# A change to a kernel

A Trainium2 kernel in raw Bass. Each change is traced through the code before it is run; then its result is given, and at the end why.

## The inputs

The reference program's inputs, by name, type and shape:

~~~text
L0_attn_x: float32 [8, 512, 128]
L0_attn_q_proj_weight: float32 [128, 128]
L0_attn_k_proj_weight: float32 [128, 128]
L0_attn_v_proj_weight: float32 [128, 128]
L0_attn_o_proj_weight: float32 [128, 128]
L0_ffn_router_w: float32 [64, 128]
L0_ffn_e_bias: float32 [64]
L0_ffn_Wg: float32 [64, 128, 64]
L0_ffn_Wu: float32 [64, 128, 64]
L0_ffn_Wd: float32 [64, 64, 128]
L0_ffn_SWg: float32 [128, 128]
L0_ffn_SWu: float32 [128, 128]
L0_ffn_SWd: float32 [128, 128]
~~~

## The kernel

This version passes the check below. Parts that the changes do not touch are left out, as marked.

~~~python
import math
from contextlib import ExitStack
import concourse.bass as bass
from concourse import mybir
F32 = mybir.dt.float32
F32R = mybir.dt.float32r
BF16 = mybir.dt.bfloat16
ALU = mybir.AluOpType
ACT = mybir.ActivationFunctionType
AX_X = mybir.AxisListType.X
P = 128
B, S, D = 8, 512, 128
NH, C = 16, 8
NT = S // P
E, I = 64, 64
PAIRS = E * I // P
SHARED = 0
UNITS = PAIRS + 1
NG = 8
GE = E // NG
TK_STEPS = 20
CONSTS = 5
TOPG = 4
ROUTE_SCALE = 2.5
EPS = 1e-5
HG = 4
GROUPS = NH // HG
RING = 8
STACK_PAIRS = NH // 2
RING_PAIRS = RING // 2
SPLIT_BY_DVE = 3
CHUNKS = 9
PARTS = 3
MAX_PARTS = 2
QK_ROWS = PARTS * PARTS * C
STACK = 96
VW = C + 1
VPAD = NH * VW + 32 - VW
BIG = 3.0e38
FOUND = 1.0e38
HEAD_COLS = 1280
KB_AT = (0, 512, 1024, 896)
ST_PARTS = ((0,), (1, 3), (2,))
MX_PARTS = ((0, 1), (2,), (3,))
HEAD = {'mx': (0.1, 0.43, 0.75), 'st': (0.15, 0.222, 0.7), 'mask': 0.82}
PACKED_HEAD = {'mx': (0.1, 0.28, 0.75), 'st': (0.179, 0.2, 0.6), 'mask': 0.92}
GROUP = {'mn': (-0.22, 0.14), 'mT': 0.42, 'pv': 0.05, 'ot': 0.67, 'on': 0.99}
PACKED_GROUP = {'mn': (-0.22, 0.19), 'mT': 0.42, 'pv': 0.1, 'ot': 0.57, 'on': 1.19}
TAIL = {'attT': 0.45, 'oproj': 1.1, 'ln': (1.25, 1.25, 1.35), 'x1': (2.05, 2.35, 2.65, 2.95), 'x1T': 3.5, 'router': 4.4, 'tk': 4.4, 'coefT': 0.6}
PACKED_TAIL = {'attT': 0.9, 'oproj': 1.437, 'ln': (1.7, 1.7, 1.8), 'x1': (2.641, 2.641, 2.641, 2.641), 'x1T': 3.553, 'router': 4.091, 'tk': 4.091, 'coefT': 0.8}
MOE_EVEN = {'u': 0.513, 'a': 0.25, 'b': 0.763, 'd': 2.813, 'h': 1.6}
MOE_ODD = {'u': 0.65, 'a': 0.15, 'b': 0.658, 'd': 2.95, 'h': 0.9, 'hi': 1.9, 'lo': 2.0}
FINISH = {'fin': 1.95, 'finT': 2.45, 'ln': (2.45, 2.5, 2.75), 'finx': (3.3, 3.6, 3.9, 4.2)}
def attention_places(max_at, st_at, pace, proj_at, stack_at, tail_at, tk_pace, head, group, tail):
    out = [(proj_at - 3.4, "ld", 0), (proj_at, "q", 0), (proj_at + 1, "k", 0), (proj_at + 2, "v", 0),
           (tail_at - 4, "ldtok", 0)]
    for step in range(2):
        out += [(proj_at + 0.5 + 0.4 * step, "qsplit", step), (proj_at + 1.5 + 0.4 * step, "ksplit", step)]
    for g in range(GROUPS):
        last = HG * (g + 1) * pace
        out += [(max_at + last + group["mT"] * pace, "mT", g)]
        out += [(st_at + last + group[kind] * pace, kind, g) for kind in ("pv", "ot", "on")]
        out += [(max_at + last + off * pace, "mn", MAX_PARTS * g + step) for step, off in enumerate(group["mn"])]
    for j in range(STACK_PAIRS):
        at = stack_at[j] if j < RING_PAIRS else st_at + 2 * (j - RING_PAIRS + 1) * pace + stack_at[RING_PAIRS]
        out.append((at, "rs", j))
    for h in range(NH):
        out += [(max_at + (h + off) * pace, "mx", 3 * h + part) for part, off in enumerate(head["mx"])]
        out += [(st_at + (h + off) * pace, "st", 3 * h + part) for part, off in enumerate(head["st"])]
        out.append((st_at + (h + head["mask"]) * pace, "mask", h))
    out += [(tail_at + tail[kind], kind, 0) for kind in ("attT", "oproj", "x1T", "router")]
    out += [(tail_at + at, "x1", t) for t, at in enumerate(tail["x1"])]
    out += [(tail_at + at, "ln", step) for step, at in enumerate(tail["ln"])]
    out += [(tail_at + tail["tk"] + tk_pace * step, "tk", step) for step in range(TK_STEPS)]
    coef_at = tail_at + tail["tk"] + tk_pace * TK_STEPS + tail["coefT"]
    out.append((coef_at, "coefT", 0))
    out += [(max(moe_place("h", UNITS + 2 * j - 3) - UNITS, coef_at) + 0.1, "c", j) for j in range(2)]
    return out
def moe_place(kind, u):
    return u + (MOE_ODD if u % 2 else MOE_EVEN)[kind]
STEADY_ARGS = (-55.75, -46.0, 2, -64.5, (-59.15, -52.9, -49.4, -47.4, 0.3), -10.25, 0.27)
PACKED_ARGS = ((5.5, 10.496, 1.05, -3.25, (2.6, 4.3, 7.839, 10.9, 0.55), 27.773, 0.094), (22.25, 27.5, 1.1, 13.708, (22.25, 24.5, 26.1, 28.35, 0.05), 56.25, 0.22))
STEADY = attention_places(*STEADY_ARGS, HEAD, GROUP, TAIL)
PACKED = {n: attention_places(*args, PACKED_HEAD, PACKED_GROUP, PACKED_TAIL) for n, args in enumerate(PACKED_ARGS)}
BEYOND = 3.558
WEIGHT_LOADS = (-5.881, -4.25, -0.25, 2.9, 5.15, 6.8, 8.95, 12.296, 15.45)
WEIGHT_SPLITS = (-0.861, 2.046, 5.9, 6.7, 9.03, 9.15, 9.249, 15.9, 15.949)
def split_down(u):
    return u % 2 == 1
def moe_places():
    out = []
    for u in range(UNITS):
        if split_down(u):
            out += [(moe_place("hi", u), "hi", u), (moe_place("lo", u), "lo", u)]
        out += [(u, "g", u)] + [(moe_place(kind, u), kind, u) for kind in ("u", "a", "b", "d")]
        if u != SHARED:
            out.append((moe_place("h", u), "h", u))
    for j in range(2, PAIRS // 2):
        out.append((moe_place("h", 2 * j - 2) + 0.05, "c", j))
    out += [(UNITS + FINISH[kind], kind, 0) for kind in ("fin", "finT")]
    out += [(UNITS + at, "finx", t) for t, at in enumerate(FINISH["finx"])]
    out += [(UNITS + at, "ln", 3 + step) for step, at in enumerate(FINISH["ln"])]
    return out
def order(first_step, last_step, batches):
    out = []
    for n in batches:
        for at, kind, i in STEADY:
            if first_step <= math.floor(n + max((at - BEYOND) / UNITS, -2)) <= last_step:
                out.append((n * UNITS + at, kind, n, i))
        if first_step <= n <= last_step:
            out += [(n * UNITS + at, kind, n, i) for at, kind, i in moe_places()]
    return [(kind, n, i) for _, kind, n, i in sorted(out, key=lambda x: x[0])]
def prologue_order():
    here = set(order(-2, -1, range(B)))
    out = [(at, kind, n, i) for n in PACKED for at, kind, i in PACKED[n] if (kind, n, i) in here]
    assert len(out) == len(here)
    out += [(at, "wld", 0, j) for j, at in enumerate(WEIGHT_LOADS)]
    out += [(at, "chunk", 0, j) for j, at in enumerate(WEIGHT_SPLITS)]
    return [(kind, n, i) for _, kind, n, i in sorted(out, key=lambda x: x[0])]
FILL = dict(mx=1, st=1, tk=1)
FILL_BEFORE, FILL_START = 8, 24
BANK_SM = ("q", "k", "v", "mx", "mT")
BANK_O = ("pv", "ot", "attT", "oproj", "x1T", "router", "coefT", "finT")
LN = ("oproj", "finT")
class Segment:
    def __init__(self, tasks):
        self.tasks = tasks
        self.numbers = {}
        for kinds in (BANK_SM, BANK_O, LN, ("q", "k")) + tuple((k,) for k in {t[0] for t in tasks}):
            here = [t for t in tasks if t[0] in kinds]
            self.numbers[kinds] = {t: n + 1 for n, t in enumerate(here)}
    def nth(self, kinds, task):
        return self.numbers.get(kinds, {}).get(task, 0)
    def last(self, kinds, task):
        here = [t for t in self.tasks[:self.tasks.index(task)] if t[0] in kinds]
        return here[-1] if here else None
    def total(self, kinds):
        return len(self.numbers.get(kinds, {}))
def build(nc, x, xT, wqT, wkT, wvT, woT, rwT, bias, Wg, Wu, Wd, SWgu, SWd, ident, causal, out):
    x_tok = x.rearrange("(b t p) d -> b p t d", t=NT, p=P)
    out_tok = out.rearrange("(b t p) d -> b p t d", t=NT, p=P)
    q_rows_dram = nc.dram_tensor("q_rows_dram", [2, PARTS, PARTS, C, NH, S], BF16).ap()
    k_rows_dram = nc.dram_tensor("k_rows_dram", [2, PARTS, PARTS, C, NH, S], BF16).ap()
    coef_dram = nc.dram_tensor("coef_dram", [2, E, S], F32).ap()
    ALL = Segment(prologue_order() + order(0, B - 1, range(B)))
    with ExitStack() as ctx:
        def sb(name, shape, dt=F32):
            return ctx.enter_context(nc.sbuf_tensor(name, shape, dt))
        def bank(name):
            return ctx.enter_context(nc.psum_tensor(name, [P, 512], F32))
        def sem(name):
            return ctx.enter_context(nc.semaphore(name))
# ... lines 153 to 176 left out
        probs = sb("probs", [P, HG, HEAD_COLS])
# ... lines 178 to 205 left out
        hid = sb("hid", [P, 3, S])
        hid_hi, hid_lo = sb("hid_hi", [P, S], F32R), sb("hid_lo", [P, S], F32R)
        coef_b = sb("coef_b", [P, 2, 2, S])
        out_sb = sb("out_sb", [P, NT, D])
        acc, pg, pu, ob = bank("acc"), bank("pg"), bank("pu"), bank("ob")
        sm_bank = bank("sm0"), bank("sm1")
        st_bank = bank("st0"), bank("st1")
# ... lines 213 to 215 left out
        ob_full, ob_free = sem("ob_full"), sem("ob_free")
# ... lines 217 to 220 left out
        maxparts_done = sem("maxparts_done")
        maxrows_in = [sem(f"maxrows_in{g}") for g in range(GROUPS)]
        st_full, exp_done = sem("st_full"), sem("exp_done")
        probs_ready = sem("probs_ready")
        var_done, rstd_done = sem("var_done"), sem("rstd_done")
        x1hi_done, coef_done = sem("x1hi_done"), sem("coef_done")
        coef_stored = sem("coef_stored")
        c_in = [sem(f"c_in{j}") for j in range(2)]
        g_full, u_full, d_full = sem("g_full"), sem("u_full"), sem("d_full")
        tanh_done, a_done, b_done = sem("tanh_done"), sem("a_done"), sem("b_done")
        h_done = sem("h_done")
        hidhi_done = sem("hidhi_done")
        low_done = sem("low_done")
        acc_free = sem("acc_free")
        out_ready, out_stored = sem("out_ready"), sem("out_stored")
        dve_step = sem("dve_step")
        wq_in, wkv_in = sem("wq_in"), sem("wkv_in")
        w_in = sem("w_in")
        id_in = sem("id_in")
        split_in = [sem(f"split_in{j}") for j in range(5)]
        hi_done = sem("hi_done")
        lo_done = sem("lo_done")
        waiting_free = sem("waiting_free")
        zero_done = sem("zero_done")
        filler_done = sem("filler_done")
        const_done = sem("const_done")
        wide, narrow = E * I // 2, E * I // 4
        waiting = probs[:, :, :].rearrange("p h c -> p (h c)")
        coef_flat = coef_b[:, :, :, :].rearrange("p a j t -> p (a j t)")
        chunks = [(SWgu, sgu_hi[:, :], sgu_lo[:, :], hid[:, 0, 0:2 * P], 0),
                  (Wg[:, 0:wide], wg_hi[:, 0:wide], wg_lo[:, 0:wide], waiting[:, 0:wide], 1),
                  (Wu[:, 0:wide], wu_hi[:, 0:wide], wu_lo[:, 0:wide], waiting[:, wide:2 * wide], 2)]
        for src, hi, lo, parts in ((Wg, wg_hi, wg_lo, (2, 3)), (Wu, wu_hi, wu_lo, (2, 3)), (Wd, wd_hi, wd_lo, (0, 1))):
            for part in parts:
                cols, half = slice(part * narrow, (part + 1) * narrow), part % 2
# ... lines 256 to 258 left out
        small = [(wo_sb, woT), (rw_sb, rwT), (bias_sb, bias.unsqueeze(0).to_broadcast([P, E])),
                 (sd_sb, SWd), (wd_sb, Wd[:, PAIRS // 2 * D:])]
        block = ctx.enter_context(nc.Block())
        def after(eng, seg, s, kinds, task, per=1):
            n = seg.nth(kinds, task)
            if n:
                eng.wait_ge(s, n * per)
        def bank_free(eng, seg, s, kinds, task, banks=1):
            n = seg.nth(kinds, task) - banks
            if n > 0:
                eng.wait_ge(s, n)
        def sm_of(seg, task):
            return sm_bank[seg.nth(BANK_SM, task) % 2]
        def for_dve(task):
            return task in (("lo", B - 1, UNITS - 2), ("h", B - 1, UNITS - 1))
        def group_nth(seg, kind, n, g):
            return sum(t[0] == kind and t[2] == g and t[1] <= n for t in seg.tasks)
        def ring_nth(seg, n, j):
            return sum(t[0] == "rs" and t[2] % RING_PAIRS == j % RING_PAIRS and (t[1], t[2]) <= (n, j)
                       for t in seg.tasks)
        @block.sync
        def _(sp):
            sp.dma_start(wq_sb[:, :], wqT).then_inc(wq_in, 16)
            def store_part(kind, par, p):
                dst = q_rows_dram[par, p] if kind == "q" else k_rows_dram[par, :, p]
                sp.dma_start(dst.rearrange("o c h t -> (c h) o t"),
                             qk_parts[:, kind == "k", p, :].unsqueeze(1).to_broadcast([P, PARTS, S]))\
                    .then_inc(parts_stored, 16)
            def tasks(seg):
                for kind, n, i in seg.tasks:
# ... lines 289 to 307 left out
                    if kind == "q" and n == 0:
                        sp.dma_start(id_sb[:, :], ident).then_inc(id_in, 16)
                        sp.dma_start(hid[:, 1, :], causal).then_inc(id_in, 16)
                    if kind == "rs" and (n, i) == (0, 1):
                        for dst, src in small:
# ... lines 313 to 326 left out
                    if kind == "rs":
                        after(sp, seg, parts_stored, ("q", "k"), ("k", n, 0), 16 * PARTS)
                        before = (n, i - RING_PAIRS) if i >= RING_PAIRS else (n - 1, i + STACK_PAIRS - RING_PAIRS)
                        after(sp, seg, st_full, ("st",), ("st", before[0], 3 * 2 * (before[1] + 1) - 1))
                        hs, j = slice(2 * i, 2 * i + 2), i % RING_PAIRS
                        for stack, dram in ((q_stack, q_rows_dram), (k_stack, k_rows_dram)):
                            sp.dma_start(stack[0:QK_ROWS, 2 * j:2 * j + 2, :],
                                         dram[par, :, :, :, hs].rearrange("a b c h t -> (a b c) h t"))\
                                .then_inc(stacked[j], 16)
                    if kind == "mT":
                        after(sp, seg, sm_free, BANK_SM, (kind, n, i))
                        dst = q_stack[QK_ROWS:QK_ROWS + MAX_PARTS, HG * i % RING:HG * i % RING + HG, :]
                        sp.dma_start(dst.rearrange("p h (t q) -> p (h t) q", q=P), max_rows[:, :])\
                            .then_inc(maxrows_in[i], 16)
                    if kind == "coefT":
                        after(sp, seg, ob_free, BANK_O, task)
                        sp.dma_start(coef_dram[par], coef_T[:, :]).then_inc(coef_stored, 16)
                    if kind == "c":
                        after(sp, seg, coef_stored, ("coefT",), ("coefT", n, 0), 16)
                        before = ("h", n, 2 * i - 2) if i >= 2 else ("h", n - 1, UNITS - 3 + 2 * i)
                        after(sp, seg, h_done, ("h",), before)
                        src = coef_dram[par, 4 * i:4 * i + 4].rearrange("(e j) t -> e (j t)", e=2)
                        sp.dma_start(coef_b[:, i % 2, :, :].rearrange("p j t -> p (j t)"),
                                     src.unsqueeze(0).to_broadcast([I, 2, 2 * S])).then_inc(c_in[i % 2], 16)
                    if kind == "finx" and i == NT - 1:
                        after(sp, seg, out_ready, ("finx",), (kind, n, i))
                        sp.dma_start(out_tok[n], out_sb[:, :, :]).then_inc(out_stored, 16)
            tasks(ALL)
            sp.wait_ge(out_stored, 16 * B)
        @block.tensor
        def _(pe):
# ... lines 358 to 360 left out
            def fill(many):
                for _ in range(many):
                    pe.matmul(acc[:, :], filler[:, 0:P], filler[:, :], start=True, stop=True)
            def split_products(psum, hi, lo, par):
                pe.matmul(psum[:, :], hi, x1_hi[:, par, :], start=True, stop=False)
                pe.matmul(psum[:, :], hi, x1_lo[:, par, :], start=False, stop=False)
                return pe.matmul(psum[:, :], lo, x1_hi[:, par, :], start=False, stop=True)
            def tasks(seg):
                before = None
                for kind, n, i in seg.tasks:
# ... lines 371 to 424 left out
                    if kind == "pv":
                        after(pe, seg, probs_ready, ("mask",), ("mask", n, HG * i + HG - 1))
                        after(pe, seg, sm_free, BANK_SM, ("v", n, 0))
                        for kb in range(NT):
                            wide = S - kb * P
                            for j in range(HG):
                                c0 = (HG * i + j) * VW
                                mm = pe.matmul(ob[32 * j:32 * j + 32, kb * P:S], v_sb[:, par, kb, c0:c0 + 32],
                                               probs[:, j, KB_AT[kb]:KB_AT[kb] + wide],
                                               start=(kb == 0), stop=(kb == NT - 1))
                        mm.then_inc(ob_full, 1)
                    if kind == "ot" or kind == "attT" or kind == "x1T" or kind == "finT":
                        if kind == "x1T":
# ... lines 438 to 440 left out
                        for t in range(NT):
                            src = {"ot": ev[:, t * P:(t + 1) * P], "attT": att[:, t, :],
                                   "x1T": x1[:, par, t, :], "finT": ev[:, t * P:(t + 1) * P]}[kind]
                            mm = pe.transpose(ob[:, t * P:(t + 1) * P], src, id_sb[:, :])
                        mm.then_inc(ob_full, 1)
                    if kind == "oproj" or kind == "router":
                        lhs, rhs, wide = (ev, wo_sb, D) if kind == "oproj" else (x1T, rw_sb, E)
                        for t in range(NT):
                            mm = pe.matmul(ob[:, t * wide:(t + 1) * wide], lhs[:, t * P:(t + 1) * P], rhs[:, :],
                                           start=True, stop=True)
                        mm.then_inc(ob_full, 1)
                    if kind == "coefT":
                        after(pe, seg, coef_done, ("coefT",), task)
                        for t in range(NT):
                            mm = pe.transpose(ob[0:E, t * P:(t + 1) * P], chosen[:, t, :], id_sb[:, :])
                        mm.then_inc(ob_full, 1)
                    if kind == "g":
                        bank_free(pe, seg, a_done, ("g",), task)
                        after(pe, seg, ob_free, BANK_O, ("x1T", n, 0))
                        w = slice((i - 1) * P, i * P)
                        hi, lo = (sgu_hi[:, 0:P], sgu_lo[:, 0:P]) if i == SHARED else (wg_hi[:, w], wg_lo[:, w])
                        split_products(pg, hi, lo, par).then_inc(g_full, 1)
                    if kind == "u":
                        bank_free(pe, seg, b_done, ("u",), task)
                        w = slice((i - 1) * P, i * P)
                        hi, lo = (sgu_hi[:, P:2 * P], sgu_lo[:, P:2 * P]) if i == SHARED else (wu_hi[:, w], wu_lo[:, w])
                        split_products(pu, hi, lo, par).then_inc(u_full, 1)
                    if kind == "d":
                        if i == SHARED:
                            after(pe, seg, acc_free, ("fin",), ("fin", n - 1, 0))
                        first, last = i == 0, i == UNITS - 1
                        if split_down(i):
                            w = slice(i // 2 * D, (i // 2 + 1) * D)
                            after(pe, seg, low_done, ("lo",), ("lo", n, i))
                            pe.matmul(acc[:, :], wd_hi[:, w], hid_hi[:, :], start=first, stop=False)
                            pe.matmul(acc[:, :], wd_hi[:, w], hid_lo[:, :], start=False, stop=False)
                            pe.matmul(acc[:, :], wd_lo[:, w], hid_hi[:, :], start=False, stop=last)\
                                .then_inc(d_full, 1)
                        else:
                            w = sd_sb[:, :] if i == SHARED else wd_sb[:, (i // 2 - 1) * D:i // 2 * D]
                            if i == SHARED:
                                after(pe, seg, b_done, ("b",), ("b", n, i))
                            else:
                                after(pe, seg, h_done, ("h",), ("h", n, i))
                            pe.matmul(acc[:, :], w, hid[:, i % 3, :], start=first, stop=last).then_inc(d_full, 1)
            pe.wait_ge(filler_done, 1)
            fill(FILL_BEFORE)
            tasks(ALL)
        @block.scalar
        def _(act):
            def tasks(seg):
                for kind, n, i in seg.tasks:
                    task = (kind, n, i)
                    par = n % 2
                    if kind == "chunk":
                        _, hi, _, place, at = chunks[i]
                        act.wait_ge(split_in[at], 16 * sum(c[4] == at for c in chunks[:i + 1]))
                        act.activation(hi, place, ACT.Copy).then_inc(hi_done, 1)
                    if kind in ("q", "k"):
                        after(act, seg, sm_full, BANK_SM, task)
                        after(act, seg, parts_stored, ("q", "k"), ("k", n - 1, 0), 16 * PARTS)
                        act.activation(qk_parts[:, kind == "k", 0, :], sm_of(seg, task)[:, :], ACT.Copy)\
                            .then_inc(part1_done, 1)
                    if kind == "st":
                        h, part = divmod(i, 3)
                        after(act, seg, st_full, ("st",), task)
                        if (n, i) == (0, 0):
                            act.wait_ge(waiting_free, SPLIT_BY_DVE)
                        if part == 0 and h % HG == 0:
                            before = ("pv", n, h // HG - 1) if h else ("pv", n - 1, GROUPS - 1)
                            after(act, seg, ob_full, BANK_O, before)
                        wide = sum(S - kb * P for kb in ST_PARTS[part])
                        at = KB_AT[ST_PARTS[part][0]]
                        act.activation(probs[:, h % HG, at:at + wide], st_bank[i % 2][:, 0:wide], ACT.Exp,
                                       scale=C ** -0.5).then_inc(exp_done, 1)
                    if kind in ("pv", "attT"):
                        after(act, seg, ob_full, BANK_O, task)
                        act.activation(ev[:, :], ob[:, :], ACT.Copy).then_inc(ob_free, 1)
                    if kind == "x1T":
                        after(act, seg, ob_full, BANK_O, task)
                        after(act, seg, coef_stored, ("coefT",), ("coefT", n - 1, 0), 16)
                        act.activation(x1T[:, :], ob[:, :], ACT.Copy)
                        after(act, seg, u_full, ("u",), ("u", n - 2, UNITS - 1))
                        act.activation(x1_hi[:, par, :], ob[:, :], ACT.Copy).then_inc(x1hi_done, 1)
                    if kind == "router":
                        after(act, seg, ob_full, BANK_O, task)
                        act.activation(th[:, :, :].rearrange("p t e -> p (t e)"), ob[:, 0:NT * E], ACT.Tanh,
                                       scale=0.5).then_inc(ob_free, 1)
                    if kind == "coefT":
                        after(act, seg, ob_full, BANK_O, task)
                        act.activation(coef_T[:, :], ob[0:E, :], ACT.Copy).then_inc(ob_free, 1)
                    if kind == "g":
                        after(act, seg, g_full, ("g",), task)
                        before = (n, i - 3) if i >= 3 else (n - 1, UNITS + i - 3)
                        if split_down(before[1]):
                            after(act, seg, low_done, ("lo",), ("lo", *before))
                        else:
                            after(act, seg, d_full, ("d",), ("d", *before))
                        act.activation(hid[:, i % 3, :], pg[:, :], ACT.Tanh, scale=0.5).then_inc(tanh_done, 1)
                    if kind == "hi":
                        after(act, seg, h_done, ("h",), ("h", n, i))
                        before = seg.last(("hi",), task)
                        if before:
                            after(act, seg, d_full, ("d",), ("d", *before[1:]))
                        act.activation(hid_hi[:, :], hid[:, i % 3, :], ACT.Copy).then_inc(hidhi_done, 1)
                    if kind == "fin":
                        after(act, seg, d_full, ("d",), ("d", n, UNITS - 1))
                        after(act, seg, ob_full, BANK_O, seg.last(("ot", "oproj", "finT"), task))
                        act.activation(ev[:, :], acc[:, :], ACT.Copy).then_inc(acc_free, 1)
            tasks(ALL)
        @block.gpsimd
        def _(pool):
            pool.memset(k_stack[64:STACK, :, :], 1.0).then_inc(zero_done, 1)
            pool.wait_ge(zero_done, 1)
            pool.memset(v_sb[:, :, :, :], 0.0).then_inc(zero_done, 1)
            def tasks(seg):
                for kind, n, i in seg.tasks:
                    task = (kind, n, i)
                    if kind == "chunk" and i >= SPLIT_BY_DVE:
                        _, hi, lo, place, _ = chunks[i]
                        pool.wait_ge(hi_done, i + 1)
                        pool.tensor_tensor(lo, place, hi.bitcast(F32), ALU.subtract).then_inc(lo_done, 1)
                    if kind == "mask":
                        after(pool, seg, exp_done, ("st",), ("st", n, 3 * i + 2))
                        blocks = probs[:, i % HG, :].rearrange("p (a b) -> p a b", b=P)
                        for diagonal in (blocks[:, 0:5:4, :], blocks[:, 7:9, :]):
                            ins = pool.affine_select(out=diagonal, in_=diagonal, compare_op=ALU.is_ge, fill=0.0,
                                                     base=0, pattern=[[0, 2], [1, P]], channel_multiplier=-1)
                        ins.then_inc(probs_ready, 1)
                    if kind == "ln" and i % 3 == 2:
                        after(pool, seg, var_done, LN, ("oproj" if i == 2 else "finT", n, 0))
                        pool.tensor_tensor(rstd[:, :], var_eps[:, :], half_power[:, :], ALU.pow)\
                            .then_inc(rstd_done, 1)
                    if kind == "h" and not for_dve(task):
                        after(pool, seg, b_done, ("b",), ("b", n, i))
                        half, j = divmod(i - 1, 2)
                        many = sum(t[0] == "c" and (t[1], t[2]) <= (n, half) and t[2] % 2 == half % 2
                                   for t in seg.tasks)
                        if many and seg.nth(("c",), ("c", n, half)):
                            pool.wait_ge(c_in[half % 2], 16 * many)
                        pool.tensor_tensor(hid[:, i % 3, :], hid[:, i % 3, :], coef_b[:, half % 2, j, :], ALU.mult)\
                            .then_inc(h_done, 1)
                    if kind == "lo" and not for_dve(task):
                        after(pool, seg, hidhi_done, ("hi",), ("hi", n, i))
                        pool.tensor_tensor(hid_lo[:, :], hid[:, i % 3, :], hid_hi[:, :].bitcast(F32),
                                           ALU.subtract).then_inc(low_done, 1)
            tasks(ALL)
        @block.vector
        def _(dve):
            steps = [0]
            last_of = {}
            def done(ins, chain):
                steps[0] += 1
                ins.then_inc(dve_step, 1)
                last_of[chain] = steps[0]
            def ready(chain):
                if chain in last_of:
                    dve.wait_ge(dve_step, last_of[chain])
# ... lines 599 to 604 left out
            def add_residual(seg, task, out, x_in):
                after(dve, seg, ob_full, BANK_O, task)
                return dve.tensor_tensor(out.rearrange("p t d -> p (t d)"), ob[:, :],
                                         x_in.rearrange("p t d -> p (t d)"), ALU.add)
            def norm_step(seg, i, task, src):
# ... lines 610 to 622 left out
                else:
                    ready("ln")
                    dve.tensor_scalar(var_eps[:, :], mv[:, :, 1], EPS, None, ALU.add).then_inc(var_done, 1)
            def normalise(seg, task, t, dst, src):
                if t == 0:
                    after(dve, seg, rstd_done, LN, task)
                return dve.tensor_scalar(dst[:, t, :], src[:, t, :], mv[:, t, 0:1], rstd[:, t:t + 1],
                                         ALU.subtract, ALU.mult)
            sfc_groups = sfc[:, :].rearrange("p (g e) -> p g e", e=GE)
            def of_pairs(out, ap, many, op):
                return dve.tensor_reduce(out, ap[:, 0:many].rearrange("p (g e) -> p g e", e=2), AX_X, op)
            def merge(many, hi, lo, hi_out):
                m = many // 2
                of_pairs(both[:, 0:m, 0], lo, many, ALU.max)
                of_pairs(both[:, 0:m, 1], hi, many, ALU.min)
                return of_pairs(hi_out, hi, many, ALU.max)
            def merge_rest(many, lo_out):
                return dve.tensor_reduce(lo_out, both[:, 0:many // 2, :], AX_X, ALU.max)
            firsts, seconds = (top_two[:, :, :, e].rearrange("p t g -> p (t g)") for e in range(2))
            def each_tile(f):
                for t in range(NT):
                    last = f(t)
                return last
            def routing_step(i):
                last = None
                if i == 0:
                    last = dve.tensor_scalar(th[:, :, :], th[:, :, :], 0.5, 0.5, ALU.mult, ALU.add)
                elif i == 1:
                    last = dve.tensor_tensor(sfc[:, :].rearrange("p (t e) -> p t e", t=NT), th[:, :, :],
                                             bias_sb[:, :].unsqueeze(1).to_broadcast([P, NT, E]), ALU.add)
                elif i == 2:
                    of_pairs(pair_hi[:, :], sfc, NT * E, ALU.max)
                    last = of_pairs(pair_lo[:, :], sfc, NT * E, ALU.min)
                elif i == 3:
                    last = merge(NT * E // 2, pair_hi, pair_lo, quad_a[:, :])
                elif i == 4:
                    last = merge_rest(NT * E // 2, quad_b[:, :])
                elif i == 5:
                    last = merge(NT * E // 4, quad_a, quad_b, firsts)
                elif i == 6:
                    last = merge_rest(NT * E // 4, seconds)
                elif i == 7:
                    last = dve.tensor_reduce(gs[:, :, 0:NG], top_two[:, :, :, :], AX_X, ALU.add)
                elif i == 8:
                    last = each_tile(lambda t: dve.max(g_top[:, t, :], gs[:, t, 0:NG]))
                elif i == 9:
                    last = dve.tensor_reduce(g_keep[:, :, 0:TOPG], g_top[:, :, 0:TOPG].unsqueeze(3), AX_X, ALU.max)
                elif i == 10:
                    last = each_tile(lambda t: dve.match_replace(g_found[:, t, :], g_keep[:, t, :], gs[:, t, :], BIG))
                elif i == 11:
                    last = dve.tensor_scalar(g_mask[:, :, :], g_found[:, :, 0:NG], FOUND, None, ALU.is_ge)
                elif i == 12:
                    last = dve.tensor_tensor(sfc_groups, sfc_groups, g_mask[:, :, :].rearrange("p t g -> p (t g)")
                                             .unsqueeze(2).to_broadcast([P, NT * NG, GE]), ALU.mult)
                elif i == 13:
                    last = each_tile(lambda t: dve.max(e_top[:, t, :], sfc[:, t * E:(t + 1) * E]))
                elif i == 14:
                    last = each_tile(lambda t: dve.match_replace(chosen[:, t, :], e_top[:, t, :],
                                                                 sfc[:, t * E:(t + 1) * E], BIG))
                elif i == 15:
                    last = dve.scalar_tensor_tensor(chosen[:, :, :], chosen[:, :, :], FOUND, th[:, :, :],
                                                    ALU.is_ge, ALU.mult)
                elif i == 16:
                    last = dve.reduce_sum(w_sum[:, :], chosen[:, :, :], AX_X)
                elif i == 17:
                    last = dve.tensor_scalar(w_sum[:, :], w_sum[:, :], 1e-20, None, ALU.add)
                elif i == 18:
                    last = dve.reciprocal(w_sum[:, :], w_sum[:, :])
                else:
                    dve.scalar_tensor_tensor(chosen[:, :, :], chosen[:, :, :], 0.5 * ROUTE_SCALE,
                                             w_sum[:, :].unsqueeze(2).to_broadcast([P, NT, E]),
                                             ALU.mult, ALU.mult).then_inc(coef_done, 1)
                    return
                done(last, "tk")
            def tasks(seg):
                steps[0] = 0
                last_of.clear()
                for kind, n, i in seg.tasks:
                    task = (kind, n, i)
                    par = n % 2
                    if kind == "chunk" and i < SPLIT_BY_DVE:
                        _, hi, lo, place, _ = chunks[i]
                        dve.wait_ge(hi_done, i + 1)
                        dve.tensor_tensor(lo, place, hi.bitcast(F32), ALU.subtract).then_inc(waiting_free, 1)
                    if kind in ("q", "k"):
                        after(dve, seg, part1_done, ("q", "k"), task)
                        bank_free(dve, seg, parts_done, ("q", "k"), task)
                        dve.tensor_tensor(rest[:, :], sm_of(seg, task)[:, :], qk_parts[:, kind == "k", 0, :],
                                          ALU.subtract).then_inc(sm_free, 1)
                    if kind in ("qsplit", "ksplit"):
                        parts = qk_parts[:, kind == "ksplit"]
# ... lines 714 to 720 left out
                    if kind == "v" and n == 0:
                        dve.wait_ge(id_in, 32)
                        dve.tensor_copy(id_bf[:, :], id_sb[:, :]).then_inc(const_done, 1)
                        dve.tensor_copy(causal_sb[:, :], hid[:, 1, :]).then_inc(const_done, 1)
                        dve.wait_ge(zero_done, 2)
                        for half in range(2):
# ... lines 727 to 748 left out
                    if kind == "mn":
# ... lines 750 to 754 left out
                        else:
                            ready("mn")
                            dve.scalar_tensor_tensor(max_parts[:, 1, :], rm, -1.0, max_parts[:, 0, :],
                                                     ALU.mult, ALU.subtract).then_inc(maxparts_done, 1)
                    if kind == "mT":
                        after(dve, seg, sm_full, BANK_SM, task)
                        before = ("mT", n, i - 1) if i else ("mT", n - 1, GROUPS - 1)
                        if seg.nth(("mT",), before):
                            dve.wait_ge(maxrows_in[before[2]], 16 * group_nth(seg, *before))
                        dve.tensor_copy(max_rows[:, :], sm_of(seg, task)[0:MAX_PARTS * HG * NT, 0:P // 2].bitcast(BF16))\
                            .then_inc(sm_free, 1)
# ... lines 766 to 769 left out
                    if kind == "on":
# ... lines 771 to 773 left out
                        dve.tensor_tensor(dst, o[:, :, :, 0:C], rden[:, :, :].unsqueeze(3)
                                          .to_broadcast([P, NT, HG, C]), ALU.mult).then_inc(ob_free, 1)
                    if kind == "oproj":
                        after(dve, seg, xtok_in, ("ldtok",), ("ldtok", n, 0), 16)
# ... lines 778 to 784 left out
                    if kind == "x1T":
                        after(dve, seg, x1hi_done, ("x1T",), task)
                        dve.tensor_tensor(x1_lo[:, par, :], ob[:, :], x1_hi[:, par, :].bitcast(F32),
                                          ALU.subtract).then_inc(ob_free, 1)
                    if kind == "tk":
                        if i == 0:
                            after(dve, seg, ob_free, BANK_O, ("router", n, 0))
                        else:
                            ready("tk")
                        routing_step(i)
                    if kind == "a":
                        after(dve, seg, tanh_done, ("g",), ("g", n, i))
                        dve.scalar_tensor_tensor(hid[:, i % 3, :], hid[:, i % 3, :], 1.0, pg[:, :],
                                                 ALU.add, ALU.mult).then_inc(a_done, 1)
                    if kind == "b":
                        after(dve, seg, a_done, ("a",), ("a", n, i))
                        after(dve, seg, u_full, ("u",), ("u", n, i))
                        if i == SHARED:
                            ins = dve.scalar_tensor_tensor(hid[:, i % 3, :], hid[:, i % 3, :], 0.5, pu[:, :],
                                                           ALU.mult, ALU.mult)
                        else:
                            ins = dve.tensor_tensor(hid[:, i % 3, :], hid[:, i % 3, :], pu[:, :], ALU.mult)
                        ins.then_inc(b_done, 1)
                    if kind == "h" and for_dve(task):
                        after(dve, seg, b_done, ("b",), ("b", n, i))
                        half, j = divmod(i - 1, 2)
                        many = sum(t[0] == "c" and (t[1], t[2]) <= (n, half) and t[2] % 2 == half % 2
                                   for t in seg.tasks)
                        if many and seg.nth(("c",), ("c", n, half)):
                            dve.wait_ge(c_in[half % 2], 16 * many)
                        dve.tensor_tensor(hid[:, i % 3, :], hid[:, i % 3, :], coef_b[:, half % 2, j, :], ALU.mult)\
                            .then_inc(h_done, 1)
                    if kind == "lo" and for_dve(task):
                        after(dve, seg, hidhi_done, ("hi",), ("hi", n, i))
                        dve.tensor_tensor(hid_lo[:, :], hid[:, i % 3, :], hid_hi[:, :].bitcast(F32),
                                           ALU.subtract).then_inc(low_done, 1)
                    if kind == "finT":
                        add_residual(seg, task, y[:, :, :], x1[:, par]).then_inc(ob_free, 1)
                    if kind == "finx":
                        if i == 0 and n > 0:
                            dve.wait_ge(out_stored, 16 * n)
                        normalise(seg, ("finT", n, 0), i, out_sb, y).then_inc(out_ready, 1)
            tasks(ALL)
def kernel(**inputs):
    import numpy as np
    import concourse.bacc as bacc
    from concourse.bass_utils import run_bass_kernel_spmd
    a = {k.removeprefix("L0_attn_").removeprefix("L0_ffn_"): np.asarray(v) for k, v in inputs.items()}
    quads = {k: a[k].reshape(E // 4, 2, 2, *a[k].shape[1:]) for k in ("Wg", "Wu", "Wd")}
    arrays = {
        "x": a["x"].reshape(B * S, D),
# ... lines 836 to 848 left out
    aps = {k: nc.dram_tensor(f"in_{k}", v.shape, mybir.dt.from_np(v.dtype), kind="ExternalInput").ap()
           for k, v in arrays.items()}
    out = nc.dram_tensor("out_0", (B * S, D), F32, kind="ExternalOutput").ap()
# ... lines 852 to 855 left out
~~~

## The check

Each version is built for the chip and then run in the instruction-level simulator with its race detector on. The run must end, and the outputs must be finite and agree with the reference within bounds. A version can fail by a data race, a semaphore race, a deadlock, NaN or inf, wrong values, a read of memory that it has not written, or a refusal by the build. The simulator fills memory that was never written with NaN and refuses most reads of bytes that still belong to an earlier tile. The race detector takes semaphore waits and drains, with what follows from them, as order. Queue order serves between TensorE's matmuls and transposes, except in the row-tile case below; on another engine it does not order a compute instruction's write after an earlier compute instruction's read, whatever the distance. It also counts as data races, when nothing orders them, two engines on one PSUM bank and 32-partition quadrant, reads included; two matmuls from different row tiles of one tiling mode into one bank and quadrant; and two Pool instructions in which different Q7 cores both read or both write the same 16 partitions, the cores being counted from each operand's start partition. A wait on an engine's compute instruction covers its earlier compute instructions. Most reads of SBUF or PSUM bytes last written under another tensor's name are refused, padding included.

## Change 1, to the kernel above

~~~diff
--- before.py
+++ after.py
@@ -76,8 +76,11 @@
     out.append((coef_at, "coefT", 0))
     out += [(max(moe_place("h", UNITS + 2 * j - 3) - UNITS, coef_at) + 0.1, "c", j) for j in range(2)]
     return out
-def moe_place(kind, u):
-    return u + (MOE_ODD if u % 2 else MOE_EVEN)[kind]
+LAST = {'u': 0.5, 'a': 0.25, 'b': 0.763, 'd': 2.813, 'h': 0.9}
+LAST_FINISH = 1.0
+def moe_place(kind, u, n=0):
+    places = (LAST, LAST) if n == B - 1 else (MOE_EVEN, MOE_ODD)
+    return u + places[u % 2][kind]
 STEADY_ARGS = (-55.75, -46.0, 2, -64.5, (-59.15, -52.9, -49.4, -47.4, 0.3), -10.25, 0.27)
 PACKED_ARGS = ((5.5, 10.496, 1.05, -3.25, (2.6, 4.3, 7.839, 10.9, 0.55), 27.773, 0.094), (22.25, 27.5, 1.1, 13.708, (22.25, 24.5, 26.1, 28.35, 0.05), 56.25, 0.22))
 STEADY = attention_places(*STEADY_ARGS, HEAD, GROUP, TAIL)
@@ -85,21 +88,22 @@
 BEYOND = 3.558
 WEIGHT_LOADS = (-5.881, -4.25, -0.25, 2.9, 5.15, 6.8, 8.95, 12.296, 15.45)
 WEIGHT_SPLITS = (-0.861, 2.046, 5.9, 6.7, 9.03, 9.15, 9.249, 15.9, 15.949)
-def split_down(u):
-    return u % 2 == 1
-def moe_places():
+def split_down(n, u):
+    return u % 2 == 1 and n < B - 1
+def moe_places(n):
     out = []
     for u in range(UNITS):
-        if split_down(u):
-            out += [(moe_place("hi", u), "hi", u), (moe_place("lo", u), "lo", u)]
-        out += [(u, "g", u)] + [(moe_place(kind, u), kind, u) for kind in ("u", "a", "b", "d")]
+        if split_down(n, u):
+            out += [(moe_place("hi", u, n), "hi", u), (moe_place("lo", u, n), "lo", u)]
+        out += [(u, "g", u)] + [(moe_place(kind, u, n), kind, u) for kind in ("u", "a", "b", "d")]
         if u != SHARED:
-            out.append((moe_place("h", u), "h", u))
+            out.append((moe_place("h", u, n), "h", u))
     for j in range(2, PAIRS // 2):
-        out.append((moe_place("h", 2 * j - 2) + 0.05, "c", j))
-    out += [(UNITS + FINISH[kind], kind, 0) for kind in ("fin", "finT")]
-    out += [(UNITS + at, "finx", t) for t, at in enumerate(FINISH["finx"])]
-    out += [(UNITS + at, "ln", 3 + step) for step, at in enumerate(FINISH["ln"])]
+        out.append((moe_place("h", 2 * j - 2, n) + 0.05, "c", j))
+    done = UNITS + (LAST_FINISH if n == B - 1 else 0)
+    out += [(done + FINISH[kind], kind, 0) for kind in ("fin", "finT")]
+    out += [(done + at, "finx", t) for t, at in enumerate(FINISH["finx"])]
+    out += [(done + at, "ln", 3 + step) for step, at in enumerate(FINISH["ln"])]
     return out
 def order(first_step, last_step, batches):
     out = []
@@ -108,7 +112,7 @@
             if first_step <= math.floor(n + max((at - BEYOND) / UNITS, -2)) <= last_step:
                 out.append((n * UNITS + at, kind, n, i))
         if first_step <= n <= last_step:
-            out += [(n * UNITS + at, kind, n, i) for at, kind, i in moe_places()]
+            out += [(n * UNITS + at, kind, n, i) for at, kind, i in moe_places(n)]
     return [(kind, n, i) for _, kind, n, i in sorted(out, key=lambda x: x[0])]
 def prologue_order():
     here = set(order(-2, -1, range(B)))
@@ -229,6 +233,7 @@
         g_full, u_full, d_full = sem("g_full"), sem("u_full"), sem("d_full")
         tanh_done, a_done, b_done = sem("tanh_done"), sem("a_done"), sem("b_done")
         h_done = sem("h_done")
+        last_h_done = sem("last_h_done")
         hidhi_done = sem("hidhi_done")
         low_done = sem("low_done")
         acc_free = sem("acc_free")
@@ -236,6 +241,7 @@
         dve_step = sem("dve_step")
         wq_in, wkv_in = sem("wq_in"), sem("wkv_in")
         w_in = sem("w_in")
+        wd_in = sem("wd_in")
         id_in = sem("id_in")
         split_in = [sem(f"split_in{j}") for j in range(5)]
         hi_done = sem("hi_done")
@@ -270,7 +276,22 @@
         def sm_of(seg, task):
             return sm_bank[seg.nth(BANK_SM, task) % 2]
         def for_dve(task):
-            return task in (("lo", B - 1, UNITS - 2), ("h", B - 1, UNITS - 1))
+            return task == ("h", B - 1, UNITS - 1)
+        def gate_bank(n, u):
+            return st_bank[0] if n == B - 1 and u % 2 else pg
+        def up_bank(n, u):
+            return st_bank[1] if n == B - 1 and u % 2 else pu
+        def one_before(n, u):
+            return (n, u - 2) if n == B - 1 and u >= 2 else (n, u - 1) if u and n < B - 1 else (n - 1, UNITS - 1)
+        probs_flat = probs[:, :, :].rearrange("p h c -> p (h c)")
+        wd_again = probs_flat[:, 0:PAIRS // 2 * D]
+        spare = [probs_flat[:, PAIRS // 2 * D + j * S:PAIRS // 2 * D + (j + 1) * S] for j in range(3)]
+        def hid_of(n, u):
+            return spare[u % 6 - 3] if n == B - 1 and u % 6 >= 3 else hid[:, u % 3, :]
+        def hid_before(n, u):
+            if n == B - 1 and u >= 3:
+                return (n, u - 6) if u >= 6 else None
+            return (n, u - 3) if u >= 3 else (n - 1, UNITS + u - 3)
         def group_nth(seg, kind, n, g):
             return sum(t[0] == kind and t[2] == g and t[1] <= n for t in seg.tasks)
         def ring_nth(seg, n, j):
@@ -338,6 +359,9 @@
                         dst = q_stack[QK_ROWS:QK_ROWS + MAX_PARTS, HG * i % RING:HG * i % RING + HG, :]
                         sp.dma_start(dst.rearrange("p h (t q) -> p (h t) q", q=P), max_rows[:, :])\
                             .then_inc(maxrows_in[i], 16)
+                    if kind == "attT" and n == B - 1:
+                        after(sp, seg, ob_full, BANK_O, ("pv", n, GROUPS - 1))
+                        sp.dma_start(wd_again, Wd[:, 0:PAIRS // 2 * D]).then_inc(wd_in, 16)
                     if kind == "coefT":
                         after(sp, seg, ob_free, BANK_O, task)
                         sp.dma_start(coef_dram[par], coef_T[:, :]).then_inc(coef_stored, 16)
@@ -455,21 +479,21 @@
                             mm = pe.transpose(ob[0:E, t * P:(t + 1) * P], chosen[:, t, :], id_sb[:, :])
                         mm.then_inc(ob_full, 1)
                     if kind == "g":
-                        bank_free(pe, seg, a_done, ("g",), task)
+                        after(pe, seg, a_done, ("a",), ("a", *one_before(n, i)))
                         after(pe, seg, ob_free, BANK_O, ("x1T", n, 0))
                         w = slice((i - 1) * P, i * P)
                         hi, lo = (sgu_hi[:, 0:P], sgu_lo[:, 0:P]) if i == SHARED else (wg_hi[:, w], wg_lo[:, w])
-                        split_products(pg, hi, lo, par).then_inc(g_full, 1)
+                        split_products(gate_bank(n, i), hi, lo, par).then_inc(g_full, 1)
                     if kind == "u":
-                        bank_free(pe, seg, b_done, ("u",), task)
+                        after(pe, seg, b_done, ("b",), ("b", *one_before(n, i)))
                         w = slice((i - 1) * P, i * P)
                         hi, lo = (sgu_hi[:, P:2 * P], sgu_lo[:, P:2 * P]) if i == SHARED else (wu_hi[:, w], wu_lo[:, w])
-                        split_products(pu, hi, lo, par).then_inc(u_full, 1)
+                        split_products(up_bank(n, i), hi, lo, par).then_inc(u_full, 1)
                     if kind == "d":
                         if i == SHARED:
                             after(pe, seg, acc_free, ("fin",), ("fin", n - 1, 0))
                         first, last = i == 0, i == UNITS - 1
-                        if split_down(i):
+                        if split_down(n, i):
                             w = slice(i // 2 * D, (i // 2 + 1) * D)
                             after(pe, seg, low_done, ("lo",), ("lo", n, i))
                             pe.matmul(acc[:, :], wd_hi[:, w], hid_hi[:, :], start=first, stop=False)
@@ -478,11 +502,16 @@
                                 .then_inc(d_full, 1)
                         else:
                             w = sd_sb[:, :] if i == SHARED else wd_sb[:, (i // 2 - 1) * D:i // 2 * D]
+                            if i % 2:
+                                w = wd_again[:, i // 2 * D:(i // 2 + 1) * D]
+                                pe.wait_ge(wd_in, 16)
                             if i == SHARED:
                                 after(pe, seg, b_done, ("b",), ("b", n, i))
+                            elif for_dve(("h", n, i)):
+                                pe.wait_ge(last_h_done, 1)
                             else:
                                 after(pe, seg, h_done, ("h",), ("h", n, i))
-                            pe.matmul(acc[:, :], w, hid[:, i % 3, :], start=first, stop=last).then_inc(d_full, 1)
+                            pe.matmul(acc[:, :], w, hid_of(n, i), start=first, stop=last).then_inc(d_full, 1)
             pe.wait_ge(filler_done, 1)
             fill(FILL_BEFORE)
             tasks(ALL)
@@ -531,12 +560,12 @@
                         act.activation(coef_T[:, :], ob[0:E, :], ACT.Copy).then_inc(ob_free, 1)
                     if kind == "g":
                         after(act, seg, g_full, ("g",), task)
-                        before = (n, i - 3) if i >= 3 else (n - 1, UNITS + i - 3)
-                        if split_down(before[1]):
+                        before = hid_before(n, i)
+                        if before and split_down(*before):
                             after(act, seg, low_done, ("lo",), ("lo", *before))
-                        else:
+                        elif before:
                             after(act, seg, d_full, ("d",), ("d", *before))
-                        act.activation(hid[:, i % 3, :], pg[:, :], ACT.Tanh, scale=0.5).then_inc(tanh_done, 1)
+                        act.activation(hid_of(n, i), gate_bank(n, i)[:, :], ACT.Tanh, scale=0.5).then_inc(tanh_done, 1)
                     if kind == "hi":
                         after(act, seg, h_done, ("h",), ("h", n, i))
                         before = seg.last(("hi",), task)
@@ -578,9 +607,9 @@
                                    for t in seg.tasks)
                         if many and seg.nth(("c",), ("c", n, half)):
                             pool.wait_ge(c_in[half % 2], 16 * many)
-                        pool.tensor_tensor(hid[:, i % 3, :], hid[:, i % 3, :], coef_b[:, half % 2, j, :], ALU.mult)\
+                        pool.tensor_tensor(hid_of(n, i), hid_of(n, i), coef_b[:, half % 2, j, :], ALU.mult)\
                             .then_inc(h_done, 1)
-                    if kind == "lo" and not for_dve(task):
+                    if kind == "lo":
                         after(pool, seg, hidhi_done, ("hi",), ("hi", n, i))
                         pool.tensor_tensor(hid_lo[:, :], hid[:, i % 3, :], hid_hi[:, :].bitcast(F32),
                                            ALU.subtract).then_inc(low_done, 1)
@@ -794,16 +823,16 @@
                         routing_step(i)
                     if kind == "a":
                         after(dve, seg, tanh_done, ("g",), ("g", n, i))
-                        dve.scalar_tensor_tensor(hid[:, i % 3, :], hid[:, i % 3, :], 1.0, pg[:, :],
+                        dve.scalar_tensor_tensor(hid_of(n, i), hid_of(n, i), 1.0, gate_bank(n, i)[:, :],
                                                  ALU.add, ALU.mult).then_inc(a_done, 1)
                     if kind == "b":
                         after(dve, seg, a_done, ("a",), ("a", n, i))
                         after(dve, seg, u_full, ("u",), ("u", n, i))
                         if i == SHARED:
-                            ins = dve.scalar_tensor_tensor(hid[:, i % 3, :], hid[:, i % 3, :], 0.5, pu[:, :],
+                            ins = dve.scalar_tensor_tensor(hid_of(n, i), hid_of(n, i), 0.5, up_bank(n, i)[:, :],
                                                            ALU.mult, ALU.mult)
                         else:
-                            ins = dve.tensor_tensor(hid[:, i % 3, :], hid[:, i % 3, :], pu[:, :], ALU.mult)
+                            ins = dve.tensor_tensor(hid_of(n, i), hid_of(n, i), up_bank(n, i)[:, :], ALU.mult)
                         ins.then_inc(b_done, 1)
                     if kind == "h" and for_dve(task):
                         after(dve, seg, b_done, ("b",), ("b", n, i))
@@ -812,12 +841,8 @@
                                    for t in seg.tasks)
                         if many and seg.nth(("c",), ("c", n, half)):
                             dve.wait_ge(c_in[half % 2], 16 * many)
-                        dve.tensor_tensor(hid[:, i % 3, :], hid[:, i % 3, :], coef_b[:, half % 2, j, :], ALU.mult)\
-                            .then_inc(h_done, 1)
-                    if kind == "lo" and for_dve(task):
-                        after(dve, seg, hidhi_done, ("hi",), ("hi", n, i))
-                        dve.tensor_tensor(hid_lo[:, :], hid[:, i % 3, :], hid_hi[:, :].bitcast(F32),
-                                           ALU.subtract).then_inc(low_done, 1)
+                        dve.tensor_tensor(hid_of(n, i), hid_of(n, i), coef_b[:, half % 2, j, :], ALU.mult)\
+                            .then_inc(last_h_done, 1)
                     if kind == "finT":
                         add_residual(seg, task, y[:, :, :], x1[:, par]).then_inc(ob_free, 1)
                     if kind == "finx":
~~~

### Trace

1. Hunks in order.
- `LAST`, `LAST_FINISH`, `moe_place(kind, u, n=0)`: new places for batch 7.
- `split_down(n, u)`, `moe_places(n)`: batch 7 has no `hi`/`lo` tasks, and its finish moves by 1.0.
- `last_h_done`, `wd_in`: two new semaphores.
- `for_dve`, `gate_bank`, `up_bank`, `one_before`, `wd_again`, `spare`, `hid_of`, `hid_before`: odd units of batch 7 use `st_bank[0]`/`st_bank[1]`; `probs` holds Wd columns and three hidden slots.
- SP `attT`: a DMA into `wd_again`.
- PE `g`, `u`, `d`: bank waits by `one_before`, new operands, `wd_in` and `last_h_done`.
- ACT `g`, Pool `h`/`lo`, DVE `a`/`b`/`h`: `hid_of`, new banks; the DVE `lo` is removed.

2. Sizes. PAIRS = 32 and UNITS = 33. `probs` has 4*1280 = 5120 columns. `wd_again` takes 0:2048, and the spares take 2048:2560, 2560:3072 and 3072:3584. All fit, are F32 and stay under the name `probs`. No new memory is allocated.

3. Does the DMA overwrite `probs` while it is used? `attT` on SP waits `ob_full` for `("pv", 7, 3)`. PE increments it on the last pv matmul, after waiting `probs_ready` for mask (7,15). Pool issued that mask after `exp_done` for st 47. Exp, mask and matmul reads are therefore all before the DMA. No cycle forms.

4. Are the reloaded columns right? Chunks take Wd parts 0 and 1, columns 0:2048, into `wd_hi`/`wd_lo`, indexed by `i // 2 * D`. `wd_again[:, i // 2 * D:...]` uses the same index: i=1 gives 0:128, i=15 gives 896:1024, i=31 gives 1920:2048. PE has `pe.wait_ge(wd_in, 16)`, the full count of one DMA, as the Trainium skill's DMA page requires. F32 stationary and F32 moving operands match those of the even units.

5. Spare slots. Unit (7,3) is the first: 3 % 6 - 3 = 0. `hid_before` returns None, so ACT has no wait there. Is the old `probs` content still being read? ACT's own `pv` task waited `ob_full` for pv (7,3) before copying to `ev`, and that increment covers the pv matmuls. Tanh writes all 512 columns before DVE or PE reads them. Units 4 and 5 are the same with slots 1 and 2.

6. Reuse of hidden slots. Unit (7,0) takes `hid[0]`, last (6,30), even, so it waits d_full; d is at 32.813 against 33. (7,1) takes `hid[1]` after (6,31), split, so it waits `low_done`; lo is at 33.0 against 34, and lo itself follows hi. (7,2) waits d (6,32), 34.813 against 35. (7,6) reuses `hid[0]` after d (7,0); (7,9) reuses spare 0 after d (7,3); (7,32), 32 % 6 = 2, reuses `hid[2]` after d (7,26). Each buffer repeats with period 6, which matches `(n, u - 6)`.

7. PSUM banks. `one_before` gives (n, u-1) for n < 7, (n-1, 32) at u = 0, and for n = 7 gives (6,32) at u = 0 and 1, then (7, u-2). For u=2 the bank is `pg`, last used by (7,0); for u=3 it is `st_bank[0]`, last used by (7,1); u=32 follows (7,30). The `a_done` wait covers the DVE read, and DVE had waited `tanh_done`, so the ACT read is covered too. `b_done` covers the up bank. For n=0, u=0 the task is absent and no wait is made, as with the old count of zero.

8. First use of the st banks by (7,1): is any exp still reading? The chain of step 3 shows that PE waited `probs_ready` for (7,15), behind exp 47, and no st follows batch 7. Concurrent reads of gate banks by ACT (u+1) and DVE (u) are now in different banks. This closes.

9. `h_done`. Batch 7 unit 32 on DVE now increments `last_h_done`, leaving `h_done` to Pool alone. Does a wait need the lost increment? d (7,32) uses `pe.wait_ge(last_h_done, 1)`; c (7,15) needs h (7,28); no batch 8 exists. h tasks keep ascending order: 33.6 for (6,32), then 34.9 for (7,1). The counts agree.

10. Coefficient slots. c (7,2) is at 2.95 and waits h (7,2) at 2.9, the last reader of half 0; h (7,5) at 5.9 waits its `c_in[0]`. c (7,3) at 4.95 waits h (7,4). c (7,15) at 28.95 precedes h (7,31) on Pool and h (7,32) on DVE. Both of those wait `c_in[1]`. The attention c places use the default n=0 and stay at 0.25 and 0.7.

11. The removed DVE `lo` carried its `hidhi_done` wait. Pool's `lo` has the same wait, and all lo tasks now have n at most 6. `low_done` has one incrementing engine. `hi` keeps its d_full wait on the previous hi.

12. Accumulator. In batch 7 all 33 products are single matmuls, start at i=0, stop at i=32. d (7,0) at 35.813 waits `acc_free` of fin (6) at 34.95. d (7,32) at 34.813 comes before fin (7) at 35.95, finT at 36.45, and ln at 36.45, 36.5 and 36.75, then finx from 37.3. Order is kept and no cycle appears. `ev` is protected by the wait on the last finT.

13. Slicing oddity. For (7,1), `wd_sb[:, (i // 2 - 1) * D:i // 2 * D]` is `wd_sb[:, -128:0]`, evaluated before `w` is replaced by `wd_again`. Does any instruction receive it? No, `if i % 2` replaces it. Whether the builder raises on an empty or negative slice is not stated; the Trainium skill does not say. It leaves a risk but no shown fault.

14. Left out: parts of kernel, `norm_step` and `tasks`, including the PE st lines. Nothing printed calls `split_down` with the old signature.

15. Weighing. Every new access has a wait that orders it, counts match, and the values are the same products in full F32. The riskiest access is the reuse of `probs` by the DMA and the spare slots, closed by the `ob_full` waits on pv (7,3) in SP and ACT. The residual doubt is the discarded slice of step 13. The forecast is that the version passes.

Verdict before the run: it passes the check (chance of passing: 77 in 100).

### Result

The version passed the check. It also gave the right result on a Trainium2 chip.

## Why change 1 passed

A near version failed with a semaphore race:

~~~text
SemaphoreRace: DVE (I-14518) increments semaphore 134:h_done from 255 to 256 and is not ordered after PE (I-7432)'s wait for it >= 254, which can be met by Pool (I-11020) (incremented it to 254) and also by this update: on hardware the wait may pass after either.
~~~

From that version to this one:

~~~diff
--- before.py
+++ after.py
@@ -234,4 +234,5 @@
         tanh_done, a_done, b_done = sem("tanh_done"), sem("a_done"), sem("b_done")
         h_done = sem("h_done")
+        last_h_done = sem("last_h_done")
         hidhi_done = sem("hidhi_done")
         low_done = sem("low_done")
@@ -507,4 +508,6 @@
                             if i == SHARED:
                                 after(pe, seg, b_done, ("b",), ("b", n, i))
+                            elif for_dve(("h", n, i)):
+                                pe.wait_ge(last_h_done, 1)
                             else:
                                 after(pe, seg, h_done, ("h",), ("h", n, i))
@@ -840,5 +843,5 @@
                             dve.wait_ge(c_in[half % 2], 16 * many)
                         dve.tensor_tensor(hid_of(n, i), hid_of(n, i), coef_b[:, half % 2, j, :], ALU.mult)\
-                            .then_inc(h_done, 1)
+                            .then_inc(last_h_done, 1)
                     if kind == "finT":
                         add_residual(seg, task, y[:, :, :], x1[:, par]).then_inc(ob_free, 1)
~~~

The easiest place to break is the last unit's `h`, which runs on DVE while Pool runs the others. PE's wait for `d` (7,30) is `h_done` >= 254, since (7,32) is number 256. DVE's `h` (7,32) waits `b_done` and `c_in[1]`. The `c` behind the latter needs only `h` (7,28), number 252. PE issues `u` (7,32), at 32.5, before `d` (7,30), at 32.813, so nothing holds DVE behind that wait or behind Pool's increment to 254.

The near version's `.then_inc(h_done, 1)` on DVE gave that message: the wait at 254 can be met by Pool or by DVE's update. Here DVE uses `.then_inc(last_h_done, 1)` and PE uses `pe.wait_ge(last_h_done, 1)`, so each of these two semaphores has one incrementing engine. The deciding rule is this: an increment that a wait did not count, and that could meet it in place of a counted one, must be ordered after the wait or after the increments that it counted.

In the passing kernel DVE also incremented `h_done`. There DVE ran `lo` (7,31) at 33.0, before `h` (7,32) at 33.6, behind `hidhi_done`. ACT's `hi` had waited `h_done` for (7,31), number 255. That chain likely protected it. The change removes it for batch 7.

The trace in hindsight. Step 9 decided it: DVE takes `last_h_done`, "leaving `h_done` to Pool alone". It asked only whether a wait misses the lost increment, not why two incrementing engines would race. Step 11 listed the removed `hidhi_done` wait without noting that it had ordered DVE's `h_done` increment. The result settles step 13: the build accepts the discarded `wd_sb` slice. Step 14 names the left-out parts; their content is not shown, but the pass leaves no fault there in this check.

To carry over. When a change removes an instruction from an engine that shares a semaphore with another, check whether its waits had ordered that engine's later increments after the other's or after the waits that those meet; if they had, look for another such order or a separate semaphore.
